# A change to a kernel

A Trainium2 kernel in raw Bass. Each change is traced through the code before it is run; then its result is given, and at the end why.

## The inputs

From the reference program:

~~~python
kernel_name = 'mk_gnn_ffn_d1_gnn_r8_1b2186'
_drawn_inputs = setup_inputs
def setup_inputs(seed: int=0):
    np.random.seed(seed)
    _w = jnp.asarray
    def _rec_inputs():
        import jax
        import jax.numpy as jnp
        _gk = jax.random.key(seed)
        x = -0.0002117 + 1 * jax.random.normal(jax.random.fold_in(_gk, 1), (6250, 256), jnp.float32)
        src = jax.random.randint(jax.random.fold_in(_gk, 2), (100000,), 0, 6250, jnp.int32)
        dst = jax.random.randint(jax.random.fold_in(_gk, 3), (100000,), 0, 6250, jnp.int32)
        _o = jnp.argsort(dst, stable=True)
        src = src[_o]
        dst = dst[_o]
        return (x, src, dst)
    x, src, dst = _rec_inputs()
    def _L0_gnn_setup():
        import jax, jax.numpy as jnp
        import numpy as np
        NEG = -1000.0
        SLOPE = 0.01
        N_NODES, N_EDGES, D_IN, D_OUT, N_HEADS = (12500, 200000, 256, 64, 4)
        key = jax.random.key(seed)
        k0, k1, k2, k3, k4 = jax.random.split(key, 5)
        h = jax.random.normal(k0, (N_NODES, D_IN), jnp.float32)
        src = jax.random.randint(k1, (N_EDGES,), 0, N_NODES)
        dst = jax.random.randint(k2, (N_EDGES,), 0, N_NODES)
        W = jax.random.normal(k3, (N_HEADS, D_IN, D_OUT), jnp.float32) / np.sqrt(D_IN)
        att = jax.random.normal(k4, (N_HEADS, 2 * D_OUT), jnp.float32) / np.sqrt(2.0 * D_OUT)
        return {'h': h, 'W': W, 'att': att, 'src': src, 'dst': dst}
    _L0_gnn_all = _L0_gnn_setup()
    _L0_gnn_in = {k: v for k, v in _L0_gnn_all.items() if k in ('W', 'att')}
    del _L0_gnn_all
    def _L0_ffn_setup():
        import jax, jax.numpy as jnp
        import numpy as np
        E = 8
        K = 2
        D = 256
        H = 512
        DOUT = 256
        EPS = 1e-05
        key = jax.random.key(seed)
        ks = jax.random.split(key, 9)
        s = 0.02
        return {'x': jax.random.normal(ks[0], (4, 1024, D), jnp.float32), 'gamma': 1.0 + 0.05 * jax.random.normal(ks[1], (D,), jnp.float32), 'beta': 0.05 * jax.random.normal(ks[2], (D,), jnp.float32), 'Wr': 0.01 * jax.random.normal(ks[3], (D, E), jnp.float32), 'br': jnp.zeros((E,), jnp.float32), 'W1': s * jax.random.normal(ks[4], (E, D, H), jnp.float32), 'b1': s * jax.random.normal(ks[5], (E, H), jnp.float32), 'W2': s * jax.random.normal(ks[6], (E, H, DOUT), jnp.float32), 'b2': s * jax.random.normal(ks[7], (E, DOUT), jnp.float32)}
    _L0_ffn_all = _L0_ffn_setup()
    _L0_ffn_in = {k: v for k, v in _L0_ffn_all.items() if k in ('gamma', 'beta', 'Wr', 'br', 'W1', 'b1', 'W2', 'b2')}
    del _L0_ffn_all
    return {'x': x, 'src': src, 'dst': dst, 'L0_gnn_W': _L0_gnn_in['W'], 'L0_gnn_att': _L0_gnn_in['att'], 'L0_ffn_gamma': _L0_ffn_in['gamma'], 'L0_ffn_beta': _L0_ffn_in['beta'], 'L0_ffn_Wr': _L0_ffn_in['Wr'], 'L0_ffn_br': _L0_ffn_in['br'], 'L0_ffn_W1': _L0_ffn_in['W1'], 'L0_ffn_b1': _L0_ffn_in['b1'], 'L0_ffn_W2': _L0_ffn_in['W2'], 'L0_ffn_b2': _L0_ffn_in['b2']}
def setup_inputs(seed=0):
    import zlib
    import numpy as np
    out = dict(_drawn_inputs(seed))
    spreads = {'L0_ffn_br': (0.0, 0.1)}
    factors = {'L0_ffn_gamma': 6.339, 'L0_ffn_beta': 5.221, 'L0_ffn_b1': 8.0, 'L0_ffn_b2': 4.402}
    for name, (base, spread) in spreads.items():
        noise = np.random.default_rng([zlib.crc32(name.encode()), seed]).standard_normal(out[name].shape)
        drawn = base * np.exp(spread * noise) if base else spread * noise
        out[name] = jnp.asarray(drawn.astype(out[name].dtype))
    for name, factor in factors.items():
        out[name] = (out[name] * factor).astype(out[name].dtype)
    return out
~~~

## The kernel

This version passes the check below. Parts that the changes do not touch are left out, as marked.

~~~python
from contextlib import ExitStack
import concourse.bass as bass
from concourse import mybir
P = 128
F32 = mybir.dt.float32
I32 = mybir.dt.int32
ALU = mybir.AluOpType
ACT = mybir.ActivationFunctionType
AX_X = mybir.AxisListType.X
DVE_ONLY = (mybir.EngineType.DVE,)
PE_ONLY = (mybir.EngineType.PE,)
WHY_IN_RANGE = "the table is clamped on the chip to the buffer's range"
N_NODES, N_EDGES = 6250, 100000
D = 256
HEADS, HD = 4, 64
HB = HD + 1
ROW = HEADS * HB + HEADS
E, TOPK, HID = 8, 2, 512
NT = -(-N_NODES // P) + 1
NP = NT * P
PAD_ROW = (NT - 1) * P
ET = -(-N_EDGES // P)
PAD_DST = 8191
SB = 32
NB = -(-(ET + NT - 2) // SB)
NB += NB % 2
STEPS = NB * SB
SJ = -(-(STEPS + 1) // P)
# ... lines 29 to 36 left out
    def __init__(self, eng, sem, base=0):
        self.eng, self.sem, self.base, self.n = eng, sem, base, 0
# ... lines 39 to 45 left out
    def sb(self, name, shape, dt=F32):
        return self.ctx.enter_context(self.nc.sbuf_tensor(name, shape, dt))
    def ps(self, name, shape):
        return self.ctx.enter_context(self.nc.psum_tensor(name, shape, F32))
    def sem(self, name):
        return self.ctx.enter_context(self.nc.semaphore(name))
    def sems(self, name, n):
        return [self.sem(f"{name}{i}") for i in range(n)]
def constants_phase(nc, K):
    with ExitStack() as ctx:
# ... lines 56 to 59 left out
        def _(pool):
            link = Chain(pool, made)
            link(nc.gpsimd.memset(K["ident"][:], 0.0))
            link(nc.gpsimd.affine_select(out=K["ident"][:], in_=K["ident"][:], compare_op=ALU.not_equal, fill=1.0,
# ... lines 64 to 68 left out
            link(nc.gpsimd.memset(K["ones"][:], 1.0))
            link(nc.gpsimd.memset(K["eps"][:], EPS))
def step_table_phase(nc, K, dram, src, dst):
    CH = ET // 2
    with ExitStack() as ctx:
# ... lines 74 to 102 left out
        def _(sp):
# ... lines 104 to 117 left out
            sp.dma_start(K["step_node"][:], n_dram[0:STEPS + SB].rearrange("(a s) -> a s", a=1)).then_inc(idx_in, 16)
# ... lines 119 to 122 left out
            for o, name in enumerate(("reset_fwd", "reset_bwd")):
                for h in range(HEADS):
                    sp.dma_start(K[name][h * SB:(h + 1) * SB],
                                 flag_dram[o, 0:STEPS].rearrange("(b k) i -> k b i", k=SB)).then_inc(rep_in, 16)
# ... lines 127 to 129 left out
        def _(pool):
# ... lines 131 to 147 left out
        def _(pe):
            pe.wait_ge(row_done, 1)
            for a in range(2):
                for c in range(2):
                    mm = nc.tensor.matmul(pb[:, 2 * a + c, 0:CH], K["ones"][0:1, :], row[0:1, a, c * CH:(c + 1) * CH],
                                          start=True, stop=True)
            mm.then_inc(bc_done, 1)
            pe.wait_ge(flags_done, 1)
            for n in range(2 * SJ):
# ... lines 157 to 159 left out
                nc.tensor.transpose(pt[:, n % 2, 0:P], source[:, n // 2, :], K["ident"][:]).then_inc(turned, 1)
        @block.vector
        def _(dve):
# ... lines 163 to 169 left out
            link(v.tensor_scalar(row[0:1, 1, :], row[0:1, 1, :], 1.0, None, ALU.add))
            link(v.tensor_tensor_scan(row[0:1, 0, :], one_row[:], row[0:1, 1, :], 0.0, ALU.mult, ALU.add))
# ... lines 172 to 177 left out
            for j in range(SJ):
                link(v.tensor_scalar(junk[:], cb[:, 0], s_col[:, j:j + 1], 0.0, ALU.is_le, ALU.add,
                                     accum_out=e_col[:, j:j + 1]))
            link(v.tensor_scalar(e_col[:], e_col[:], float(ET - 1), None, ALU.min))
            for j in range(SJ):
                link(v.scalar_tensor_tensor(out=junk[:], in0=iota_e[:], scalar=e_col[:, j:j + 1], in1=cb[:, 1],
                                            op0=ALU.is_equal, op1=ALU.mult, accum_out=d_col[:, j:j + 1]))
            link(v.tensor_tensor(n_col[:], s_col[:], d_col[:], ALU.subtract))
            link(v.tensor_scalar(n_col[:], n_col[:], float(NT - 1), 0.0, ALU.min, ALU.max))
            link(v.tensor_scalar(base_col[:], n_col[:], float(P), None, ALU.mult))
# ... lines 188 to 196 left out
            link(v.tensor_scalar(same[:], same[:], 1.0, BIG, ALU.subtract, ALU.mult))
# ... lines 198 to 204 left out
def chain_table_phase(nc, K):
    with ExitStack() as ctx:
        m = Mem(nc, ctx)
        first = m.sb("first_loc", [1, NB])
# ... lines 209 to 212 left out
        def _(pe):
            pe.wait_ge(first_done, 1)
            nc.tensor.matmul(pf[:, 0:NB], K["ones"][0:1, :], first[:], start=True, stop=True).then_inc(f_bc, 1)
        @block.vector
        def _(dve):
            v = nc.vector
            link = Chain(dve, dch)
            v.tensor_copy(first[:], K["loc_dst"][0:1, 0:STEPS].rearrange("a (b k) -> a b k", k=SB)[:, :, 0]
# ... lines 221 to 225 left out
            link(v.tensor_scalar(K["first_node"][:], pf[:, 0:NB], K["iota_col"][:, 0:1], None, ALU.is_equal))
def mean_and_rstd(nc, dve, link, stats, mean, rstd, tmp, var_ready, std_ready, n):
# ... lines 228 to 230 left out
    link(v.tensor_tensor(mean, me, mo, ALU.add))
    link(v.tensor_scalar(mean, mean, 0.5, None, ALU.mult))
    link(v.tensor_tensor(tmp, me, mo, ALU.subtract))
    link(v.tensor_tensor(tmp, tmp, tmp, ALU.mult))
    link(v.tensor_scalar(tmp, tmp, D / 4.0, None, ALU.mult))
    link(v.tensor_tensor(tmp, tmp, half[:, :, 0, 2], ALU.add))
    link(v.tensor_tensor(tmp, tmp, half[:, :, 1, 2], ALU.add))
    v.tensor_scalar(rstd, tmp, 1.0 / D, None, ALU.mult).then_inc(var_ready, 1)
    dve.wait_ge(std_ready, n)
    link(v.reciprocal(rstd, rstd))
def node_phase(nc, K, dram, x, W, att):
    ZC = HEADS * HD
    CHUNKS = 5
    TC = NT // CHUNKS
    with ExitStack() as ctx:
# ... lines 246 to 254 left out
        t_ps, z_ps, a_ps = m.ps("t_ps", [P, 2, 512]), m.ps("z_ps", [P, 2, 512]), m.ps("a_ps", [P, 512])
# ... lines 256 to 262 left out
        def _(sp):
# ... lines 264 to 271 left out
            with sp.Fori(0, NT // 2) as i:
                for u in range(2):
                    sp.wait_ge(z_copied, i * 2 + (u + 1))
                    sp.dma_start(dram["z_table"][bass.ds((i * 2 + u) * P, P), :], zrow[:, u, :]
# ... lines 276 to 279 left out
        def _(pe):
            pe.sem_inc(xn_free, 2)
            pe.wait_ge(w_s, 16 * (HEADS + 1))
            pe.wait_ge(K["setup"], 1)
            nc.tensor.matmul(a_ps[:], K["ones"][0:1, :], att_in[:], start=True, stop=True).then_inc(att_bc, 1)
            pe.wait_ge(w_ready, 1)
            with pe.Fori(0, NT // 2) as i:
                for u in range(2):
                    pe.wait_ge(xn_done, i * 2 + (u + 1))
                    for k in range(2):
                        mm = nc.tensor.transpose(t_ps[:, u, k * P:(k + 1) * P], xn[:, u, k * P:(k + 1) * P],
                                                 K["ident"][:])
                    mm.then_inc(xt_done, 1)
                    pe.wait_ge(xt_copied, i * 2 + (u + 1))
                    pe.wait_ge(z_free, i * 2 + (u + 1))
                    for k in range(2):
                        mm = nc.tensor.matmul(z_ps[:, u, 0:ZC + 2 * HEADS], xT[:, u, k, :], w_all[:, k, :],
                                              start=(k == 0), stop=(k == 1))
                    mm.then_inc(z_done, 1)
        @block.scalar
        def _(act):
            act.wait_ge(var_ready, 1)
            nc.scalar.activation(rstd[:], rstd[:], ACT.Sqrt, bias=K["eps"][:, 0:1]).then_inc(std_ready, 1)
            with act.Fori(0, NT // 2) as i:
                for u in range(2):
                    act.wait_ge(xt_done, i * 2 + (u + 1))
                    act.wait_ge(z_free, i * 2 + (u + 1))
                    nc.scalar.copy(xT[:, u].rearrange("p k n -> p (k n)"), t_ps[:, u, 0:2 * P]).then_inc(xt_copied, 1)
        @block.vector
        def _(dve):
            v = nc.vector
            link = Chain(dve, dch)
            dve.sem_inc(z_free, 2)
            link(v.memset(zrow[:], 1.0))
            link(v.memset(K["acc"][:], 0.0))
            dve.sem_inc(K["setup"], 1)
            dve.wait_ge(att_bc, 1)
            a4 = a_ps[:].rearrange("p (h o f) -> p o h f", h=HEADS, o=2)
            for k in range(2):
                link(v.tensor_copy(w_all[:, k, 0:ZC].rearrange("p (h f) -> p h f", h=HEADS), w_in[:, k]))
                for o in range(2):
                    link(v.tensor_tensor(prod[:, k, o], w_in[:, k], a4[:, o], ALU.mult))
                    link(v.tensor_reduce(w_all[:, k, ZC + o * HEADS:ZC + (o + 1) * HEADS], prod[:, k, o], AX_X,
                                         ALU.add))
            dve.sem_inc(w_ready, 1)
            for c in range(CHUNKS):
                dve.wait_ge(x_in[c], 16)
                with dve.Fori(c * TC, (c + 1) * TC) as t:
                    v.bn_stats(stats[:, bass.ds(t, 1), :].rearrange("p a c -> p (a c)"),
                               xr[:, bass.ds(t, 1), :].rearrange("p a c -> p (a c)")).then_inc(stats_done, 1)
            dve.wait_ge(stats_done, NT)
            mean_and_rstd(nc, dve, link, stats[:], mean[:], rstd[:], tmp[:], var_ready, std_ready, 1)
            def normalise(t, u, count):
                dve.wait_ge(xt_done, count) if count is not None else None
                v.tensor_scalar(xn[:, u], xr[:, bass.ds(t, 1), :].rearrange("p a c -> p (a c)"),
                                mean[:, bass.ds(t, 1)], rstd[:, bass.ds(t, 1)],
                                ALU.subtract, ALU.mult).then_inc(xn_done, 1)
            v.tensor_scalar(xn[:, 0], xr[:, 0, :], mean[:, 0:1], rstd[:, 0:1], ALU.subtract, ALU.mult
                            ).then_inc(xn_done, 1)
            v.tensor_scalar(xn[:, 1], xr[:, 1, :], mean[:, 1:2], rstd[:, 1:2], ALU.subtract, ALU.mult
                            ).then_inc(xn_done, 1)
            def take_rows(t, u, i):
# ... lines 342 to 344 left out
                v.tensor_copy(zrow[:, u, 0:HEADS * HB].rearrange("p (h f) -> p h f", h=HEADS)[:, :, 0:HD],
                              z_ps[:, u, 0:ZC].rearrange("p (h f) -> p h f", h=HEADS)).then_inc(zch, 1)
                v.tensor_copy(zrow[:, u, HEADS * HB:], z_ps[:, u, ZC:ZC + HEADS]).then_inc(zch, 1)
                v.tensor_copy(K["ed"][:, bass.ds(t, 1), :].rearrange("p a h -> p (a h)"),
                              z_ps[:, u, ZC + HEADS:ZC + 2 * HEADS]).then_inc(z_free, 1)
                dve.wait_ge(zch, t * 2 + 2)
                dve.sem_inc(z_copied, 1)
# ... lines 352 to 361 left out
def lasting(nc, ctx):
    m = Mem(nc, ctx)
    return {
        "ident": m.sb("ident", [P, P]), "iota_row": m.sb("iota_row", [P, P]), "iota_col": m.sb("iota_col", [P, 1]),
        "ones": m.sb("ones", [P, P]), "eps": m.sb("eps", [P, 1]), "setup": m.sem("setup"),
        "acc": m.sb("acc", [P, NT, HEADS * HB]),
    }
def graph_tables(nc, ctx):
    m = Mem(nc, ctx)
    return {
        "step_node": m.sb("step_node", [1, STEPS + SB], I32),
        "loc_dst": m.sb("loc_dst", [P, SP]),
        "src_idx": m.sb("src_idx", [P, SP], I32),
        "reset_fwd": m.sb("reset_fwd", [P, NB, P]),
        "reset_bwd": m.sb("reset_bwd", [P, NB, P]),
        "whole": m.sb("whole", [P, 2, NB]),
        "goes_on": m.sb("goes_on", [1, NB]), "first_node": m.sb("first_node", [P, NB]),
        "ed": m.sb("ed", [P, NT, HEADS]),
    }
def expert_buffers(nc, ctx):
    m = Mem(nc, ctx)
    return {
        "w1": m.sb("w1_all", [P, 2, E * HID]), "w2": m.sb("w2_all", [P, 4, E * D]),
        "b1": m.sb("b1_all", [P, E * HID]), "b2": m.sb("b2_all", [P, E * D]), "weights_in": m.sem("weights_in"),
        "tile_expert": m.sb("tile_expert", [1, ST_ + 2], I32), "slot_w": m.sb("slot_w", [ST_ + 2, P]),
        "xn_now": m.sb("xn_now", [P, 2, D]),
    }
def edge_phase(nc, K, dram):
# ... lines 390 to 395 stand in the diff
        onehot = m.sb("onehot", [P, 2, SB, P])
        onehot_t = m.sb("onehot_t", [P, 2, 4, P])
        idx = m.sb("edge_idx", [P, 2, SB], I32)
        sc, sc2 = m.sb("scores", [P, HEADS, SB]), m.sb("scores2", [P, HEADS, SB])
        fwd, bwd, top = m.sb("fwd", [P, P]), m.sb("bwd", [P, P]), m.sb("top", [P, P])
        ends = m.sb("chain_in", [1, 2, 2, HK])
        chain = m.sb("chain_max", [1, 2, HK])
        enter = m.sb("chain_enter", [1, 2, P])
        init = m.sb("chain_init", [P, 2])
        mx4, dl4, g4 = m.sb("mx4", [1, HEADS]), m.sb("dl4", [1, HEADS]), m.sb("g4", [1, HEADS])
# ... lines 406 to 412 stand in the diff
        issuing = m.sem("edge_gathers_issuing")
        oh_built, oh_free, oht_ps, oht_sb, oht_free = (m.sem("oh_built"), m.sem("oh_free"), m.sem("oht_ps"),
                                                       m.sem("oht_sb"), m.sem("oht_free"))
        ed_done, dch = m.sem("ed_done"), m.sem("dve_edge")
        sc_ready, sc_turned, ends_ready, ends_turned = (m.sem("sc_ready"), m.sem("sc_turned"), m.sem("ends_ready"),
                                                        m.sem("ends_turned"))
        chain_ready, init_done, dl_ready, g_done, enter_ready = (m.sem("chain_ready"), m.sem("init_done"), m.sem("dl_ready"),
                                                    m.sem("g_done"), m.sem("enter_ready"))
# ... lines 421 to 426 stand in the diff
        @block.gpsimd
        def _(pool):
            pool.sem_inc(rows_free, 2)
            with pool.Fori(0, NB // 2) as i:
                for u in range(2):
                    pool.wait_ge(rows_free, i * 2 + (u + 1))
                    nc.gpsimd.tensor_copy(idx[:, u], K["src_idx"][:, bass.ds(i * (2 * SB) + u * SB, SB)]
                                          ).then_inc(idx_c, 1)
                    pool.wait_ge(idx_c, i * 2 + (u + 1))
                    pool.sem_inc(issuing, 1)
                    for k in range(SB):
                        nc.gpsimd.indirect_dma_start(
                            out=rows[:, u, k, :], out_offset=None, in_=dram["z_table"],
                            in_offset=bass.IndirectOffsetOnAxis(ap=idx[:, u, k:k + 1], axis=0)
                        ).then_inc(gath[u], 16)
        @block.tensor
        def _(pe):
# ... lines 444 to 496 stand in the diff
                for g in groups:
                    act.wait_ge(oht_ps, b * G4 + (g + 1))
                    act.wait_ge(ed_done, b * G4 + (g - 1)) if not isinstance(b, int) else (
                        act.wait_ge(ed_done, g - 1) if g >= 2 else None)
                    nc.scalar.copy(onehot_t[:, g % 2].rearrange("p q n -> p (q n)"), t_ps[:, g % 2, :]
                                   ).then_inc(oht_sb, 1)
            copy_turned(0, range(G4))
# ... lines 504 to 516 stand in the diff
            PER = 26
            def build_onehots(b, u, groups):
                for g in groups:
                    loc = K["loc_dst"][:, bass.ds(b * SB + g * 8, 8)]
                    v.tensor_tensor(onehot[:, u, g * 8:(g + 1) * 8, :],
                                    loc.unsqueeze(2).broadcast_to([P, 8, P]),
                                    K["iota_row"][:].unsqueeze(1).broadcast_to([P, 8, P]),
                                    ALU.is_equal).then_inc(oh_built, 1)
            start = Chain(dve, dch)
            start(v.memset(ends[:], -BIG))
            dve.sem_inc(acc_done, 1)
            build_onehots(0, 0, range(S8))
            with dve.Fori(0, NB // 2) as i:
                for u in range(2):
                    b = i * 2 + u
                    link = Chain(dve, dch, i * (2 * PER) + (u * PER + 1))
                    link(v.tensor_copy(whole_now[:], K["whole"][:, :, bass.ds(b, 1)].rearrange("p o b -> p (o b)")))
                    dve.wait_ge(ed_done, b * G4 + G4)
                    dve.wait_ge(gath[u], i * (16 * SB) + 16 * SB)
                    es = rows[:, u, :, HEADS * HB:ROW].rearrange("p k h -> p h k")
                    link(v.tensor_tensor(sc2[:], ed_ps[:, 0:P].rearrange("p (k h) -> p h k", h=HEADS), es, ALU.add))
                    link(v.scalar_tensor_tensor(out=sc[:], in0=sc2[:], scalar=SLOPE, in1=sc2[:], op0=ALU.mult,
# ... lines 539 to 552 stand in the diff
                            ends[0:1, o].rearrange("a x (h k) -> a (x h) k", h=HEADS)[:, :, 1 - o:1 - o + SB],
                            small[0:1, 2 * o * P:(2 * o + 2) * P].rearrange("a (x k) -> a x k", k=SB)))
                    v.tensor_tensor_scan(chain[0:1, 0], ends[0:1, 0, 1], ends[0:1, 0, 0], -BIG, ALU.add, ALU.max
                                         ).then_inc(chain_ready, 1)
                    v.tensor_tensor_scan(chain[0:1, 1, ::-1], ends[0:1, 1, 1, ::-1], ends[0:1, 1, 0, ::-1], -BIG,
                                         ALU.add, ALU.max).then_inc(chain_ready, 1)
                    dve.wait_ge(chain_ready, b * 2 + 2)
                    for o in range(2):
                        v.tensor_copy(heads(enter[0:1, o]), heads(chain[0:1, o])[:, :, o:o + SB]
                                      ).then_inc(enter_ready, 1)
                    carry = heads(ends[0:1, 0, 0])[:, :, 0]
                    link(v.tensor_tensor(mx4[:], carry, heads(chain[0:1, 1])[:, :, 0], ALU.max))
                    link(v.tensor_tensor(dl4[:], carry, mx4[:], ALU.subtract))
# ... lines 566 to 572 stand in the diff
                    link.n += 1
                    link(v.tensor_tensor_scan(bwd[:, ::-1], rb, e_ps[:, 0:P][:, ::-1], init[:, 1:2], ALU.add, ALU.max))
                    dve.wait_ge(g_done, b + 1)
                    v.tensor_scalar(g4[:], g4[:], 1.0, None, ALU.subtract).then_inc(gm_ready, 1)
                    link(v.tensor_tensor(top[:], fwd[:], bwd[:], ALU.max))
                    v.tensor_tensor(top[:], e_ps[:, 0:P], top[:], ALU.subtract).then_inc(x_ready, 1)
                    dve.wait_ge(gm_bc, b + 1)
                    link(v.tensor_scalar(node_scale[:], small[:, 0:HEADS], K["first_node"][:, bass.ds(b, 1)], 1.0,
                                         ALU.mult, ALU.add))
# ... lines 582 to 616 stand in the diff
    NR = NT * E
    KT = TOPK * NT
    acc, table = K["acc"], dram["slot_table"]
    with ExitStack() as ctx:
        m = Mem(nc, ctx)
        xin = m.sb("x_chunk", [P, 2, TC, D])
        stats, mean, rstd, tmp = (m.sb("stats2", [P, NT, 6]), m.sb("mean2", [P, NT]), m.sb("rstd2", [P, NT]),
                                  m.sb("ln_tmp2", [P, NT]))
        den, den2 = m.sb("den", [P, NT, HEADS]), m.sb("den2", [P, NT, HEADS])
        att = m.sb("att_out", [P, 2, D])
        gam, bet, br_b = m.sb("gamma_b", [P, D]), m.sb("beta_b", [P, D]), m.sb("br_b", [P, E])
        wr = m.sb("wr", [P, 2, E])
        xT = m.sb("xT2", [P, 2, 2, P])
        lg, lg2 = m.sb("logits", [P, NT, E]), m.sb("logits2", [P, NT, E])
        iota_e, valid = m.sb("iota_expert", [P, E]), m.sb("valid", [P, NT])
        tok_f, tok_i = m.sb("token_f", [P, NT]), m.sb("token_i", [P, NT], I32)
        best, which = m.sb("best", [P, TOPK, NT]), m.sb("which", [P, TOPK, NT])
# ... lines 634 to 641 left out
        before = m.sb("before", [P, P])
# ... lines 643 to 646 left out
        t_ps, l_ps, r_ps = m.ps("t2_ps", [P, 2, 512]), m.ps("l_ps", [P, 2, 512]), m.ps("r_ps", [P, 4, 512])
# ... lines 648 to 657 left out
        def tile(t):
            return acc[:, bass.ds(t, 1), 0:D].rearrange("p a f -> p (a f)")
        @block.sync
        def _(sp):
# ... lines 662 to 664 left out
            for o, a in ((gam, gamma), (bet, beta), (br_b, br)):
                sp.dma_start(o[:], a.rearrange("(o d) -> o d", o=1).broadcast_to([P, a.shape[0]])
# ... lines 667 to 675 left out
            for c in range(CHUNKS):
                sp.wait_ge(x_used, (c + 1) * TC)
                sp.dma_start(out[c * TC * P:(c + 1) * TC * P, :].rearrange("(t p) d -> p t d", p=P),
                             acc[:, c * TC:(c + 1) * TC, 0:D]).then_inc(x1_out, 16)
            with sp.Fori(0, NT // 2) as i:
                for u in range(2):
                    sp.wait_ge(norm_c, i * 2 + (u + 1))
                    sp.dma_start(dram["xn"][bass.ds((i * 2 + u) * P, P), :], M["xn_now"][:, u]).then_inc(xn_out[u], 16)
# ... lines 684 to 688 left out
        def _(pool):
# ... lines 690 to 694 left out
            pool.sem_inc(made, 1)
# ... lines 696 to 702 left out
            link(g.affine_select(out=before[:], in_=K["ones"][:], compare_op=ALU.is_gt, fill=0.0, base=0,
                                 pattern=[[1, P]], channel_multiplier=-1))
            pool.sem_inc(made, 1)
            pool.wait_ge(pay_done, 1)
            pool.wait_ge(blank_out, 16)
            def scatter_pair(i):
                for u in range(2):
                    if not isinstance(i, int):
                        pool.wait_ge(scat[u], i * (16 * TOPK))
                    g.tensor_copy(pay_now[:, u].rearrange("p k c -> p (k c)"),
                                  pay[:, bass.ds(i * 2 + u, 1)].rearrange("p a k c -> p (a k c)")).then_inc(now_c, 1)
                    g.tensor_copy(pos_now[:, u], pos_i[:, bass.ds(i * 2 + u, 1)].rearrange("p a k -> p (a k)")
                                  ).then_inc(now_c, 1)
                    pool.wait_ge(now_c, i * 4 + (2 * u + 2))
                    pool.sem_inc(issuing, 1)
# ... lines 718 to 727 left out
        def _(pe):
            pe.wait_ge(small_in, 64)
            with pe.Fori(0, NT // 2) as i:
                for u in range(2):
                    pe.wait_ge(norm_c, i * 2 + (u + 1))
                    for k in range(2):
                        mm = nc.tensor.transpose(t_ps[:, u, k * P:(k + 1) * P], M["xn_now"][:, u, k * P:(k + 1) * P],
                                                 K["ident"][:])
                    mm.then_inc(xt_done, 1)
                    pe.wait_ge(xt_cp, i * 2 + (u + 1))
                    pe.wait_ge(l_free, i * 2 + (u + 1))
                    for k in range(2):
                        mm = nc.tensor.matmul(l_ps[:, u, 0:E], xT[:, u, k, :], wr[:, k, :], start=(k == 0),
                                              stop=(k == 1))
                    mm.then_inc(l_done, 1)
            pe.wait_ge(oh_done, 1)
            pe.wait_ge(made, 2)
            for k in range(TOPK):
                rhs = oh[:, k].rearrange("p t e -> p (t e)")
                nc.tensor.matmul(r_ps[:, k, 0:NR], before[:], rhs, start=True, stop=True)
                mm = nc.tensor.matmul(r_ps[:, 2 + k, 0:NR], K["ones"][:], rhs, start=True, stop=True)
            mm.then_inc(r_done, 1)
        @block.scalar
        def _(act):
# ... lines 752 to 757 left out
            act.dma_start(M["b1"][:], b1.rearrange("(o e) h -> o (e h)", o=1).broadcast_to([P, E * HID])
                          ).then_inc(w_in, 16)
            act.dma_start(M["b2"][:], b2.rearrange("(o e) h -> o (e h)", o=1).broadcast_to([P, E * D])
# ... lines 761 to 764 left out
            with act.Fori(0, NT // 2) as i:
                for u in range(2):
                    act.wait_ge(xt_done, i * 2 + (u + 1))
                    act.wait_ge(l_free, i * 2 + (u + 1))
                    nc.scalar.copy(xT[:, u].rearrange("p k n -> p (k n)"), t_ps[:, u, 0:2 * P]).then_inc(xt_cp, 1)
# ... lines 770 to 773 left out
        def _(dve):
            v = nc.vector
            link = Chain(dve, dch)
            dve.sem_inc(l_free, 2)
            d_in = acc[:].rearrange("p t (h f) -> p t h f", h=HEADS)[:, :, :, HD]
            link(v.tensor_scalar(den2[:], d_in, 0.0, None, ALU.is_le))
            link(v.tensor_tensor(den[:], d_in, den2[:], ALU.add))
            link(v.reciprocal(den[:], den[:]))
            for c in range(CHUNKS):
                dve.wait_ge(x_in[c % 2], 16 * (c // 2 + 1))
                with dve.Fori(0, TC) as i:
                    t = i + c * TC
                    a = acc[:, bass.ds(t, 1), :].rearrange("p a (h f) -> p (a h) f", h=HEADS)
                    v.tensor_tensor(att[:, 0].rearrange("p (h f) -> p h f", h=HEADS), a[:, :, 0:HD],
                                    den[:, bass.ds(t, 1), :].rearrange("p a h -> p (a h)").unsqueeze(2)
                                    .broadcast_to([P, HEADS, HD]), ALU.mult).then_inc(ach, 1)
                    dve.wait_ge(ach, t + 1)
                    v.tensor_tensor(tile(t), att[:, 0], xin[:, c % 2, bass.ds(i, 1), :].rearrange("p a d -> p (a d)"),
                                    ALU.add).then_inc(x_used, 1)
                    dve.wait_ge(x_used, t + 1)
                    v.bn_stats(stats[:, bass.ds(t, 1), :].rearrange("p a c -> p (a c)"), tile(t)).then_inc(st_done, 1)
# ... lines 795 to 797 left out
            with dve.Fori(0, NT) as t:
                v.tensor_scalar(tile(t), tile(t), mean[:, bass.ds(t, 1)], rstd[:, bass.ds(t, 1)],
                                ALU.subtract, ALU.mult).then_inc(ach, 1)
                dve.wait_ge(ach, t + (NT + 1))
                v.bn_stats(stats[:, bass.ds(t, 1), :].rearrange("p a c -> p (a c)"), tile(t)).then_inc(st_done, 1)
# ... lines 803 to 805 left out
            def normalise(t, u):
                xn = M["xn_now"][:, u]
                v.tensor_scalar(xn, tile(t), mean[:, bass.ds(t, 1)], rstd[:, bass.ds(t, 1)],
                                ALU.subtract, ALU.mult).then_inc(ach, 1)
                dve.wait_ge(ach, t * 2 + (2 * NT + 1))
                v.tensor_tensor(xn, xn, gam[:], ALU.mult).then_inc(ach, 1)
                dve.wait_ge(ach, t * 2 + (2 * NT + 2))
                v.tensor_tensor(xn, xn, bet[:], ALU.add).then_inc(norm_c, 1)
            def take_logits(t, u):
                dve.wait_ge(l_done, t + 1)
                v.tensor_tensor(lg[:, bass.ds(t, 1), :].rearrange("p a e -> p (a e)"), l_ps[:, u, 0:E], br_b[:],
                                ALU.add).then_inc(l_free, 1)
# ... lines 818 to 828 left out
            ie = iota_e[:].unsqueeze(1).broadcast_to([P, NT, E])
            link(v.tensor_scalar(valid[:], tok_f[:], float(N_NODES), None, ALU.is_lt))
            for k in range(TOPK):
                src_l = (lg, lg2)[k]
                bk, wk = best[:, k].unsqueeze(2), which[:, k].unsqueeze(2)
                link(v.tensor_reduce(best[:, k], src_l[:], AX_X, ALU.max))
                link(v.tensor_tensor(cand[:], src_l[:], bk.broadcast_to([P, NT, E]), ALU.is_equal))
                link(v.tensor_scalar(cand[:], cand[:], 1.0, -float(E), ALU.subtract, ALU.mult))
                link(v.tensor_tensor(cand[:], cand[:], ie, ALU.add))
                link(v.tensor_reduce(which[:, k], cand[:], AX_X, ALU.min))
                link(v.tensor_tensor(oh[:, k], ie, wk.broadcast_to([P, NT, E]), ALU.is_equal))
                if k == 0:
                    link(v.tensor_scalar(cand[:], oh[:, 0], -BIG, None, ALU.mult))
                    link(v.tensor_tensor(lg2[:], lg[:], cand[:], ALU.add))
                link(v.tensor_tensor(oh[:, k], oh[:, k], valid[:].unsqueeze(2).broadcast_to([P, NT, E]), ALU.mult))
            dve.sem_inc(oh_done, 1)
            v.tensor_tensor(wgt[:, 1, :], best[:, 1, :], best[:, 0, :], ALU.subtract).then_inc(ex_in, 1)
            dve.wait_ge(ex_out, 1)
            link(v.tensor_scalar(wgt[:, 0, :], wgt[:, 1, :], 1.0, None, ALU.add))
            link(v.reciprocal(wgt[:, 0, :], wgt[:, 0, :]))
            link(v.tensor_tensor(wgt[:, 1, :], wgt[:, 1, :], wgt[:, 0, :], ALU.mult))
# ... lines 850 to 854 left out
            link(v.tensor_tensor_scan(inc[:].rearrange(fl), keep[:].rearrange(fl), tot[:].rearrange(fl), 0.0,
                                      ALU.mult, ALU.add))
            link(v.tensor_tensor(gt[:], inc[:, :, KT - 1:KT].broadcast_to([P, E, ST_]),
                                 jt[:].unsqueeze(1).broadcast_to([P, E, ST_]), ALU.is_gt))
            link(v.tensor_reduce(ntl[:], gt[:], AX_X, ALU.add))
            link(v.tensor_tensor_scan(ctl[:], K["ones"][:, 0:E], ntl[:], 0.0, ALU.mult, ALU.add))
            link(v.tensor_tensor(base[:], ctl[:], ntl[:], ALU.subtract))
            link(v.tensor_scalar(base[:], base[:], float(P), None, ALU.mult))
            link(v.tensor_tensor(inc[:], inc[:], tot[:], ALU.subtract))
            link(v.tensor_tensor(inc[:], inc[:], base[:].unsqueeze(2).broadcast_to([P, E, KT]), ALU.add))
            for k in range(TOPK):
                link(v.tensor_tensor(rank[:, k], r_ps[:, k, 0:NR].rearrange("p (t e) -> p t e", e=E),
                                     inc[:, :, k * NT:(k + 1) * NT].rearrange("p e t -> p t e"), ALU.add))
            link(v.tensor_tensor(rank[:], rank[:], oh[:], ALU.mult))
            link(v.tensor_reduce(pos[:], rank[:], AX_X, ALU.add))
            link(v.tensor_scalar(tmp[:], valid[:], 0.0, None, ALU.is_equal))
            link(v.tensor_scalar(mean[:], tok_f[:], float((ST_ + 2) * P - (NT - 2) * P), None, ALU.add))
            link(v.tensor_tensor(mean[:], mean[:], tmp[:], ALU.mult))
            link(v.tensor_scalar(tmp[:], tmp[:], 2.0 * P, None, ALU.mult))
            for k in range(TOPK):
                if k:
                    link(v.tensor_tensor(mean[:], mean[:], tmp[:], ALU.add))
                link(v.tensor_tensor(pos_i[:, :, k], pos[:, k], mean[:], ALU.add))
                link(v.tensor_copy(pay[:, :, k, 0], tok_i[:]))
                link(v.tensor_copy(pay[:, :, k, 1].bitcast(F32), wgt[:, k]))
            dve.sem_inc(pay_done, 1)
            link(v.tensor_tensor(exp_f[:], ctl[0:1].unsqueeze(1).broadcast_to([1, ST_ + 2, E]),
                                 jrow[:].unsqueeze(2).broadcast_to([1, ST_ + 2, E]), ALU.is_le))
            link(v.tensor_reduce(exp_s[:], exp_f[:], AX_X, ALU.add))
            link(v.tensor_scalar(M["tile_expert"][:], exp_s[:], float(E - 1), None, ALU.min))
def expert_phase(nc, K, M, dram, out):
    table = dram["slot_table"]
    with ExitStack() as ctx:
# ... lines 888 to 894 left out
        x_ps, h_ps, t_ps, y_ps = (m.ps("x_ps", [P, 1, 512]), m.ps("h_ps", [P, 2, 512]), m.ps("ht_ps", [P, 2, 512]),
# ... lines 896 to 907 left out
        def _(sp):
# ... lines 909 to 911 left out
        def _(pool):
            g = nc.gpsimd
            def gather(t, u, n):
                g.tensor_copy(g_idx[:, u:u + 1], tok[:, bass.ds(t, 1)]).then_inc(ic, 1)
                pool.wait_ge(ic, n + 1)
                pool.sem_inc(issuing, 1)
# ... lines 918 to 923 left out
            def pair(i):
                for u in range(2):
# ... lines 926 to 930 left out
                    pool.sem_inc(y_free, 1)
                    g.tensor_copy(s_idx[:, u:u + 1], tok[:, bass.ds(i * 2 + u, 1)]).then_inc(ic, 1)
                    pool.wait_ge(ic, i * 4 + (2 * u + 4))
                    pool.sem_inc(issuing, 1)
                    g.indirect_dma_start(out=out, in_=ysb[:, u], in_offset=None, compute_op=ALU.add,
# ... lines 936 to 944 left out
        def _(pe):
            ident = K["ident"][:]
            pe.wait_ge(rawf_done, 1)
            n = ST_ + 2
            nc.tensor.transpose(s_ps[:, 0:n], rawf[:], ident[0:n, 0:n])
            nc.tensor.transpose(s_ps[:, P:P + n], M["slot_w"][0:n, :], ident[0:n, 0:n]).then_inc(s_t, 1)
            def turn_x(u, i, t):
# ... lines 952 to 954 left out
                for k in range(2):
                    mm = nc.tensor.transpose(x_ps[:, 0, k * P:(k + 1) * P], xg[:, u, k * P:(k + 1) * P], ident)
                mm.then_inc(xt_done, 1)
            def up(u, t, e):
                pe.wait_ge(xt_cp, t + 1)
                for k in range(2):
                    mm = nc.tensor.matmul(h_ps[:, u, :], xT[:, u, k, :],
                                          M["w1"][:, k, bass.ds(e * HID, HID)], start=(k == 0), stop=(k == 1))
                mm.then_inc(h_done, 1)
            def turn_h(u, t):
                pe.wait_ge(hg_done, t + 1)
                for k in range(4):
                    mm = nc.tensor.transpose(t_ps[:, u, k * P:(k + 1) * P], hg[:, u, k * P:(k + 1) * P], ident)
                mm.then_inc(ht_done, 1)
            def down(u, t, e):
                pe.wait_ge(ht_cp, t + 1)
                for k in range(4):
                    mm = nc.tensor.matmul(y_ps[:, u, 0:D], hT[:, u, k, :], M["w2"][:, k, bass.ds(e * D, D)],
                                          start=(k == 0), stop=(k == 3))
                mm.then_inc(y_done, 1)
            def experts(t, n):
                return nc.values_load_multi_w_load_instructions(
                    M["tile_expert"][0:1, bass.ds(t, n)], engines=PE_ONLY, min_val=0, max_val=E - 1,
                    skip_runtime_bounds_check_because=WHY_IN_RANGE)[1]
# ... lines 979 to 992 left out
        def _(act):
# ... lines 994 to 1005 left out
        def _(dve):
            v = nc.vector
            link = Chain(dve, dch)
            dve.sem_inc(y_free, 1)
            dve.sem_inc(y_ps_free, 2)
            dve.sem_inc(hb_done, 1)
# ... lines 1012 to 1017 left out
            dve.sem_inc(ready, 1)
            dve.wait_ge(M["weights_in"], 16 * 8)
            def experts(t, n):
                return nc.values_load_multi_w_load_instructions(
                    M["tile_expert"][0:1, bass.ds(t, n)], engines=DVE_ONLY, min_val=0, max_val=E - 1,
                    skip_runtime_bounds_check_because=WHY_IN_RANGE)[1]
            def bias_h(u, t, e):
                dve.wait_ge(h_done, t + 1)
                v.tensor_tensor(hb[:, u], h_ps[:, u, :], M["b1"][:, bass.ds(e * HID, HID)], ALU.add
                                ).then_inc(hb_done, 1)
            bias_h(0, 0, experts(0, 1)[0])
            with dve.Fori(0, ST_ // 2) as i:
                ex = experts(i * 2, 3)
                for u in range(2):
                    t = i * 2 + u
                    dve.wait_ge(ht_done, t + 1)
                    v.tensor_copy(hT[:, u].rearrange("p k n -> p (k n)"), t_ps[:, u, :]).then_inc(ht_cp, 1)
# ... lines 1035 to 1037 left out
                    v.tensor_tensor(ysb[:, u], y_ps[:, u, 0:D], M["b2"][:, bass.ds(ex[u] * D, D)], ALU.add
                                    ).then_inc(y_ps_free, 1)
                    dve.wait_ge(y_ps_free, t + 3)
                    v.tensor_scalar(ysb[:, u], ysb[:, u], wgt[:, bass.ds(t, 1)], None, ALU.mult).then_inc(ysb_done, 1)
def build(nc, x, src, dst, W, att, gamma, beta, Wr, br, W1, b1, W2, b2, out):
# ... lines 1043 to 1050 left out
    with ExitStack() as ctx:
        K = lasting(nc, ctx)
# ... lines 1053 to 1059 left out
        M = expert_buffers(nc, ctx)
# ... lines 1061 to 1086 left out
~~~

## The check

Each version is built for the chip and then run in the instruction-level simulator with its race detector on. The run must end, and the outputs must be finite and agree with the reference within bounds. A version can fail by a data race, a semaphore race, a deadlock, NaN or inf, wrong values, a read of memory that it has not written, or a refusal by the build. The simulator fills memory that was never written with NaN and refuses most reads of bytes that still belong to an earlier tile.

## Change 1, to the kernel above

~~~diff
--- before.py
+++ after.py
@@ -390,6 +390,7 @@
     G4 = SB // 4
     S8 = SB // 8
     HK = HEADS * (SB + 1)
+    Y = 4
     with ExitStack() as ctx:
         m = Mem(nc, ctx)
         rows = m.sb("edge_rows", [P, 2, SB, ROW])
@@ -406,7 +407,7 @@
         node_scale = m.sb("node_scale", [P, HEADS])
         whole_now = m.sb("whole_now", [P, 2])
         wt = m.sb("weights", [P, 2, HEADS, SB])
-        y = m.sb("weighted", [P, 2, HEADS * HB])
+        y = m.sb("weighted", [P, Y, HEADS * HB])
         t_ps, ed_ps, e_ps = m.ps("oh_ps", [P, 2, 512]), m.ps("ed_ps", [P, 512]), m.ps("e_ps", [P, 512])
         small, out_ps = m.ps("small_ps", [P, 512]), m.ps("out_ps", [P, 2, 512])
         gath, rows_free, idx_c = m.sems("gathered", 2), m.sem("rows_free"), m.sem("idx_copied")
@@ -421,6 +422,7 @@
         gm_ready, gm_bc, x_ready, x_turned, w_done = (m.sem("gm_ready"), m.sem("gm_bc"), m.sem("x_ready"),
                                                       m.sem("x_turned"), m.sem("w_done"))
         y_ready, mm_done, acc_done = m.sem("y_ready"), m.sem("mm_done"), m.sem("acc_done")
+        sums_ok = m.sem("sums_ok")
         block = ctx.enter_context(nc.Block())
         def heads(ap):
             return ap.rearrange("a (h k) -> a h k", h=HEADS)
@@ -444,53 +446,65 @@
             ident = K["ident"][:]
             pe.sem_inc(oht_free, 2)
             pe.sem_inc(oh_free, 2)
-            def turn_onehots(b, u, groups):
-                for g in groups:
-                    pe.wait_ge(oh_built, b * S8 + (g // 2 + 1))
-                    for q in range(4):
-                        mm = nc.tensor.transpose(t_ps[:, g % 2, q * P:(q + 1) * P], onehot[:, u, g * 4 + q, :], ident)
-                    mm.then_inc(oht_ps, 1)
-                    if g % 2 == 0:
-                        _, node = nc.values_load_multi_w_load_instructions(
-                            K["step_node"][0:1, bass.ds(b * SB + g * 4, 8)], engines=PE_ONLY, min_val=0,
-                            max_val=NT - 1, skip_runtime_bounds_check_because=WHY_IN_RANGE)
-                    pe.wait_ge(oht_sb, b * G4 + (g + 1))
-                    for q in range(4):
-                        k = g * 4 + q
-                        mm = nc.tensor.matmul(ed_ps[:, k * HEADS:(k + 1) * HEADS], onehot_t[:, g % 2, q, :],
-                                              K["ed"][:, bass.ds(node[k % 8], 1), :].rearrange("p a h -> p (a h)"),
-                                              start=True, stop=True)
-                    mm.then_inc(ed_done, 1)
-            turn_onehots(0, 0, range(G4))
+            def turn_group(b, u, g):
+                pe.wait_ge(oh_built, b * S8 + (g // 2 + 1))
+                for q in range(4):
+                    mm = nc.tensor.transpose(t_ps[:, g % 2, q * P:(q + 1) * P], onehot[:, u, g * 4 + q, :], ident)
+                mm.then_inc(oht_ps, 1)
+            def dst_scores(b, g, node):
+                pe.wait_ge(oht_sb, b * G4 + (g + 1))
+                for q in range(4):
+                    k = g * 4 + q
+                    mm = nc.tensor.matmul(ed_ps[:, k * HEADS:(k + 1) * HEADS], onehot_t[:, g % 2, q, :],
+                                          K["ed"][:, bass.ds(node[k % 8], 1), :].rearrange("p a h -> p (a h)"),
+                                          start=True, stop=True)
+                mm.then_inc(ed_done, 1)
+            def nodes_of(b, g):
+                return nc.values_load_multi_w_load_instructions(
+                    K["step_node"][0:1, bass.ds(b * SB + g * 4, 8)], engines=PE_ONLY, min_val=0,
+                    max_val=NT - 1, skip_runtime_bounds_check_because=WHY_IN_RANGE)[1]
+            pe.sem_inc(mm_done, Y)
+            node = None
+            for g in range(G4):
+                turn_group(0, 0, g)
+                if g % 2 == 0:
+                    node = nodes_of(0, g)
+                dst_scores(0, g, node)
             with pe.Fori(0, NB // 2) as i:
                 for u in range(2):
                     b = i * 2 + u
                     pe.wait_ge(sc_ready, b + 1)
                     nc.tensor.transpose(e_ps[:, 0:P], sc[:].rearrange("p h k -> p (h k)"), ident).then_inc(sc_turned, 1)
-                    turn_onehots(b + 1, 1 - u, range(0, 2))
                     pe.wait_ge(ends_ready, b * 2 + 2)
                     for o, col in enumerate((fwd[:, P - 1:P], bwd[:, 0:1])):
                         nc.tensor.transpose(small[0:1, 2 * o * P:(2 * o + 1) * P], col, ident)
                         mm = nc.tensor.transpose(small[0:1, (2 * o + 1) * P:(2 * o + 2) * P], whole_now[:, o:o + 1],
                                                  ident)
                     mm.then_inc(ends_turned, 1)
-                    turn_onehots(b + 1, 1 - u, range(2, 6))
                     pe.wait_ge(enter_ready, b * 2 + 2)
                     for o in range(2):
-                        mm = nc.tensor.matmul(small[:, o:o + 1], enter[0:1, o],
-                                              K["ones"][0:1, 0:1], start=True, stop=True)
+                        mm = nc.tensor.matmul(small[:, o:o + 1], enter[0:1, o], K["ones"][0:1, 0:1], start=True,
+                                              stop=True)
                     mm.then_inc(init_done, 1)
-                    turn_onehots(b + 1, 1 - u, range(6, 8))
                     pe.wait_ge(gm_ready, b + 1)
                     nc.tensor.matmul(small[:, 0:HEADS], K["ones"][0:1, :], g4[:], start=True, stop=True
                                      ).then_inc(gm_bc, 1)
                     pe.wait_ge(x_ready, b + 1)
                     nc.tensor.transpose(e_ps[:, 0:P], top[:], ident).then_inc(x_turned, 1)
-                    for k in range(SB):
-                        pe.wait_ge(y_ready, b * SB + (k + 1))
-                        mm = nc.tensor.matmul(out_ps[:, k % 2, 0:HEADS * HB], onehot[:, u, k, :], y[:, k % 2],
-                                              start=True, stop=True)
-                        mm.then_inc(mm_done, 1)
+                    for g in range(G4):
+                        for q in range(4):
+                            k = g * 4 + q
+                            pe.wait_ge(y_ready, b * SB + (k + 1))
+                            if k:
+                                pe.wait_ge(sums_ok, b * SB + k)
+                            nc.tensor.matmul(out_ps[:, u, 0:HEADS * HB], onehot[:, u, k, :], y[:, k % Y],
+                                             start=(k == 0), stop=True, skip_group_check=True).then_inc(mm_done, 1)
+                        if g:
+                            dst_scores(b + 1, g - 1, node)
+                        if g % 2 == 0:
+                            node = nodes_of(b + 1, g)
+                        turn_group(b + 1, 1 - u, g)
+                    dst_scores(b + 1, G4 - 1, node)
         @block.scalar
         def _(act):
             def copy_turned(b, groups):
@@ -504,13 +518,12 @@
             with act.Fori(0, NB // 2) as i:
                 for u in range(2):
                     b = i * 2 + u
-                    copy_turned(b + 1, range(0, 6))
                     act.wait_ge(dl_ready, b + 1)
                     nc.scalar.activation(g4[:], dl4[:], ACT.Exp).then_inc(g_done, 1)
-                    copy_turned(b + 1, range(6, 8))
                     act.wait_ge(x_turned, b + 1)
                     nc.scalar.activation(wt[:, u].rearrange("p h k -> p (h k)"), e_ps[:, 0:P], ACT.Exp
                                          ).then_inc(w_done, 1)
+                    copy_turned(b + 1, range(G4))
         @block.vector
         def _(dve):
             v = nc.vector
@@ -539,14 +552,12 @@
                                                 op1=ALU.max))
                     link(v.tensor_scalar(sc2[:], sc[:], 0.0, NEG, ALU.is_equal, ALU.mult))
                     v.tensor_tensor(sc[:], sc[:], sc2[:], ALU.add).then_inc(sc_ready, 1)
-                    build_onehots(b + 1, 1 - u, range(0, 1))
                     dve.wait_ge(sc_turned, b + 1)
                     rf = K["reset_fwd"][:, bass.ds(b, 1), :].rearrange("p a i -> p (a i)")
                     rb = K["reset_bwd"][:, bass.ds(b, 1), :].rearrange("p a i -> p (a i)")
                     v.tensor_tensor_scan(fwd[:], rf, e_ps[:, 0:P], -BIG, ALU.add, ALU.max).then_inc(ends_ready, 1)
                     v.tensor_tensor_scan(bwd[:, ::-1], rb, e_ps[:, 0:P][:, ::-1],
                                          -BIG, ALU.add, ALU.max).then_inc(ends_ready, 1)
-                    build_onehots(b + 1, 1 - u, range(1, 3))
                     dve.wait_ge(ends_turned, b + 1)
                     for o in range(2):
                         link(v.tensor_copy(
@@ -566,7 +577,6 @@
                     v.tensor_scalar(dl4[:], dl4[:], K["goes_on"][:, bass.ds(b, 1)], None, ALU.mult
                                     ).then_inc(dl_ready, 1)
                     link(v.tensor_copy(carry, heads(chain[0:1, 0])[:, :, SB]))
-                    build_onehots(b + 1, 1 - u, range(3, 4))
                     dve.wait_ge(init_done, b + 1)
                     link(v.tensor_copy(init[:], small[:, 0:2]))
                     v.tensor_tensor_scan(fwd[:], rf, e_ps[:, 0:P], init[:, 0:1], ALU.add, ALU.max).then_inc(dch, 1)
@@ -582,35 +592,45 @@
                     dve.wait_ge(w_done, b + 1)
                     for k in range(SB + 1):
                         if k < SB:
-                            v.tensor_tensor(y[:, k % 2].rearrange("p (h f) -> p h f", h=HEADS),
+                            dve.wait_ge(mm_done, b * SB + (k + 1))
+                            v.tensor_tensor(y[:, k % Y].rearrange("p (h f) -> p h f", h=HEADS),
                                             rows[:, u, k, 0:HEADS * HB].rearrange("p (h f) -> p h f", h=HEADS),
                                             wt[:, u, :, k:k + 1].broadcast_to([P, HEADS, HB]), ALU.mult
                                             ).then_inc(y_ready, 1)
+                        j = k - 1
+                        if j >= 0 and j % 8 == 0 or k == 0:
+                            first = max(j, 0)
+                            if k == 0 or j:
+                                _, nodes = nc.values_load_multi_w_load_instructions(
+                                    K["step_node"][0:1, bass.ds(b * SB + first, 9)], engines=DVE_ONLY, min_val=0,
+                                    max_val=NT - 1, skip_runtime_bounds_check_because=WHY_IN_RANGE)
+                        sums = K["acc"][:, bass.ds(nodes[max(j, 0) % 8], 1), :]
+                        flat = sums.rearrange("p a f -> p (a f)")
+                        if k == 0:
+                            dve.wait_ge(acc_done, b + 1)
+                            link(v.tensor_tensor(sums.rearrange("p a (h f) -> p (a h) f", h=HEADS),
+                                                 sums.rearrange("p a (h f) -> p (a h) f", h=HEADS),
+                                                 node_scale[:].unsqueeze(2).broadcast_to([P, HEADS, HB]), ALU.mult))
+                        elif k < SB:
+                            with dve.If(nodes[j % 8] != nodes[j % 8 + 1]):
+                                dve.wait_ge(mm_done, b * SB + (j + 1 + Y))
+                                v.tensor_tensor(flat, out_ps[:, u, 0:HEADS * HB], flat, ALU.add)
+                                dve.drain()
+                                v.memset(out_ps[:, u, 0:HEADS * HB], 0.0)
+                                dve.drain().then_inc(sums_ok, 1)
+                            with dve.Else():
+                                dve.sem_inc(sums_ok, 1)
+                        else:
+                            dve.wait_ge(mm_done, b * SB + (SB + Y))
+                            v.tensor_tensor(flat, out_ps[:, u, 0:HEADS * HB], flat, ALU.add).then_inc(acc_done, 1)
+                            dve.sem_inc(sums_ok, 1)
+                            dve.sem_inc(rows_free, 1)
                         if k % 8 == 0 and k < SB:
-                            nodes_before = nodes if k else None
-                            _, nodes = nc.values_load_multi_w_load_instructions(
-                                K["step_node"][0:1, bass.ds(b * SB + k, 8)], engines=DVE_ONLY, min_val=0,
-                                max_val=NT - 1, skip_runtime_bounds_check_because=WHY_IN_RANGE)
-                        if k == 0:
-                            dve.wait_ge(acc_done, b * SB + 1)
-                            a = K["acc"][:, bass.ds(nodes[0], 1), :].rearrange("p a (h f) -> p (a h) f", h=HEADS)
-                            link(v.tensor_tensor(a, a, node_scale[:].unsqueeze(2).broadcast_to([P, HEADS, HB]),
-                                                 ALU.mult))
-                        else:
-                            j = k - 1
-                            node = (nodes_before if k % 8 == 0 and k < SB else nodes)[j % 8]
-                            dve.wait_ge(mm_done, b * SB + k)
-                            if j:
-                                dve.wait_ge(acc_done, b * SB + (j + 1))
-                            a = K["acc"][:, bass.ds(node, 1), :].rearrange("p a f -> p (a f)")
-                            v.tensor_tensor(a, out_ps[:, j % 2, 0:HEADS * HB], a, ALU.add).then_inc(acc_done, 1)
-                        if k == SB - 1:
-                            dve.wait_ge(y_ready, b * SB + SB)
-                            dve.sem_inc(rows_free, 1)
+                            build_onehots(b + 1, 1 - u, range(k // 8, k // 8 + 1))
                     while link.n < PER:
                         link.n += 1
                         dve.sem_inc(dch, 1)
-            dve.wait_ge(acc_done, STEPS + 1)
+            dve.wait_ge(acc_done, NB + 1)
 def token_phase(nc, K, M, dram, x, gamma, beta, Wr, br, W1, b1, W2, b2, out):
     CHUNKS = 10
     TC = NT // CHUNKS
~~~

### Trace

**Step 1. The hunks.**
1. `Y = 4` is a new constant.
2. `y` grows from two to four slots, adding 2·260·4 = 2080 B per partition.
3. `sums_ok` is a new semaphore.
4. PE: `turn_onehots` is split into `turn_group`, `dst_scores` and `nodes_of`. `mm_done` is pre-raised by Y. The next block's turns move into the output loop. `out_ps` is indexed by `u`, with `start=(k == 0)`.
5. ACT: all eight copies of the next block follow the weight `Exp`.
6. DVE: three hunks remove `build_onehots` calls from the scan part.
7. DVE output loop: nine nodes are loaded at a time, an `If`/`Else` flushes `out_ps`, and `acc_done` counts blocks. The one-hot builds move here, and the last wait becomes `NB + 1`.

**Step 2. Space.** NT = 50, and ET = 782 gives NB = 26 and STEPS = 832. Lasting buffers: 52000 + 3·512 + 8 = 53544 B. Graph tables: `step_node` 3456, the resets 26624, the small ones 1216, and `loc_dst` with `src_idx`. SP is on a left-out line; 896 columns would give 7168 B, for 38464 in all. Edge phase: `rows` 67584, `onehot` 32768, `onehot_t` 4096, idx and scores 1280, fwd/bwd/top 1536, ends/chain/enter 4192, small ones 80, `wt` 1024, `y` 4160, which is 116720. The sum is 208728 B against about 208 KiB, so about 4 KB is spare. Whether the left-out lines of `build` hold anything else alive cannot be seen. The printed buffers fit. PSUM stays at 2+1+1+1+2 = 7 banks.

**Step 3. Do the `y` slots get overwritten early?** DVE waits `mm_done >= b*SB + (k + 1)` before writing `y[:, k % Y]`. With the pre-raise of 4, block 0 k=0..3 pass with no matmul done. At k=4 the wait is 5, which is matmul 0 finished, the last reader of slot 0. At block 1 k=0 the wait is 33, which is 29 matmuls, so matmul 28 (slot 0) is finished. 32 divides by 4, so slots carry on across blocks. The increments sit on the matmuls themselves, which the Trainium skill's PSUM page calls a completion signal.

**Step 4. Does each matmul meet a settled bank?** PE waits `sums_ok >= b*SB + k` for k ≥ 1. DVE raises it once at each k=1..31 and once at k=32, so 32 per block. In block 0, matmul 1 needs 1, which comes from DVE k=1 (j=0). If nodes differ, DVE waits `mm_done >= j + 1 + Y` = 5, matmul 0 done; then it adds, drains, memsets, and the second drain gives the increment. Matmul 31 needs 31, the increment at k=31. In block 1, matmul 1 needs 33. PE is thus held off the bank during the read and the memset. On the `Else` path no engine other than PE touches the bank.

**Step 5. Can a later `sem_inc` overtake the drain's increment?** DVE k=5 takes the `If` and k=6 the `Else`. If the k=6 increment landed first, matmul 5 would start during the memset. The PSUM page says a drain waits for the engine to go fully idle and names it as the place for a standalone barrier's increment. The later `dve.sem_inc` follows it in DVE's own stream, so a drain that holds the stream keeps the counts in order. This remains the most delicate ordering.

**Step 6. The early `sums_ok` at k=32.** `dve.sem_inc(sums_ok, 1)` follows the last add without waiting for it. The first matmul using that value is in block b+1, in bank 1-u, so it cannot touch the add's bank. Bank u comes back at block b+2, k=0, which needs `y_ready`. DVE reaches that only after block b+1's `acc_done >= b + 2`, the block-b add's own completion. This is ordered.

**Step 7. Accumulation bits.** Matmul k=0 has `start=True` on [128, 260]: it clears the bank's bits, sets these columns and overwrites. Later ones have `start=False` and add. After a flush the memset leaves the bits set, as the PSUM page says of VectorE writes, so the next matmul adds onto 0.0. The memset is fp32, legal in PSUM. The add has one PSUM and one SBUF input. No unwritten byte is read.

**Step 8. Node indices.** k=0 loads steps 0..8; k=1 has j=0 and skips the load. At k=8, j=7 compares `nodes[7]` with `nodes[8]`. k=9 loads 8..16, k=17 loads 16..24, k=25 loads 24..32. At k=32 `nodes[7]` is step 31. The furthest read is 25·32+32 = 832, inside STEPS+SB = 864. Each flush adds a run of equal nodes to that node's `acc`, the same sum as before. The scaling of the first node comes before any add, closed by its `link`.

**Step 9. Order on `acc`.** The adds inside the `If` are drained. The last add raises `acc_done`: 1 from the start, then one per block. Block b waits `b + 1`; the end waits `NB + 1` = 27, which is 1 + 26. Counts agree. `rows_free` rises after `mm_done >= b*SB + 36`, so every `y` multiply has been read, hence completed.

**Step 10. One-hots.** At block b, k=0, 8, 16, 24 DVE builds groups into `onehot[:, 1 - u]`. Its previous readers are block b-1's matmuls, all waited for at that block's k=32, and transposes before them. For block 0 nothing has read slot 1. PE's `turn_group(b + 1, 1 - u, g)` waits for group g//2, built at k = 8·(g//2) ≤ 4g.

**Step 11. Deadlock?** After matmuls 4g..4g+3, PE does `dst_scores(g-1)`, needing ACT's copy g-1, then turns g. ACT has passed the block's `Exp` by then, because `y` needed `w_done`. ACT copy g needs `ed_done` only through g-2. DVE's flush at k=4g+4 needs matmul 4g+3, issued before those turns. DVE's next block needs all eight `ed_done`, the last from `dst_scores(b + 1, G4 - 1, node)` before PE's next wait. No cycle appears.

**Step 12. `t_ps`, `ed_ps` and node registers on PE.** Turn g follows `dst_scores(g-1)`, which waited for copy g-1, so bank g%2 is already copied. `ed_ps` of block b was read before `sc_ready`, and PE writes it later. At g=2, `dst_scores(1)` uses nodes 4..7 before `nodes_of(2)` replaces them. The last index is 26·32+24+8 = 864, at the bound.

**Step 13. Removed builds in the scan.** They carried no waits. Each pair around them keeps its own wait: `sc_turned`, `ends_turned`, `init_done`. The number of `link` calls per block is unchanged, so PER = 26 still pads correctly.

**Step 14. Weighing.** No count, slot or bank disagrees. The riskiest access is the memset of `out_ps[:, u]` beside the next matmul, closed by `dve.drain().then_inc(sums_ok, 1)` against `pe.wait_ge(sums_ok, b * SB + k)`. What remains is how the checker orders a drain against plain `sem_inc` calls, and the thin space. The forecast is a pass.

Verdict before the run: it passes the check (chance of passing: 77 in 100).

### Result

The version passed the check.

## Why change 1 passed

A near version failed with a semaphore race:

~~~text
SemaphoreRace: DVE (I-3208) increments semaphore 170:sums_ok from 16 to 17 and is not ordered after PE (I-1631)'s wait for it >= 16, which can be met by DVE (I-3155) (incremented it to 16) and also by this update: on hardware the wait may pass after either.
~~~

From that version to this one:

~~~diff
--- before.py
+++ after.py
@@ -617,5 +617,6 @@
                                 v.tensor_tensor(flat, out_ps[:, u, 0:HEADS * HB], flat, ALU.add)
                                 dve.drain()
-                                v.memset(out_ps[:, u, 0:HEADS * HB], 0.0).then_inc(sums_ok, 1)
+                                v.memset(out_ps[:, u, 0:HEADS * HB], 0.0)
+                                dve.drain().then_inc(sums_ok, 1)
                             with dve.Else():
                                 dve.sem_inc(sums_ok, 1)
~~~

The weakest point is the hand-over of `out_ps[:, u, 0:HEADS * HB]` from DVE back to PE after a node boundary. PE adds step k only after `pe.wait_ge(sums_ok, b * SB + k)`, and DVE must first have read the sum and zeroed it.

The near version put the increment on the memset. In the branch without a flush, `dve.sem_inc(sums_ok, 1)` is a bare increment that does not wait for the memset. The message says PE's wait for 16 can be met by I-3155 (15 to 16) or by I-3208. Likely I-3155 is the memset and I-3208 the `Else` increment of the next step: a flush would first wait for PE's matmul, which is ordered after that PE wait. The `y` wait does not help, since at k=17 it asks only for matmul 13.

The passing version ends the flush with `dve.drain().then_inc(sums_ok, 1)`. The rule comes from the message (one wait, two increments that can meet it) and the Trainium skill's PSUM page: sequencer increments wait for dispatch, not completion, while a drain waits for an idle engine. The pass bears out that a following `sem_inc` then does not overtake it.

On a chip. No chip run of this version is shown, and a pass in the simulator leaves that open.

The trace in hindsight. Step 5 decided it: its k=5 flush and k=6 `Else` are the near version's race in small numbers, and it closed on the drain. The pass settles step 14's doubt about how the checker orders the drain against plain increments, and step 2's doubt about space.

Step 1 is false in "three hunks remove `build_onehots` calls": two hunks remove three calls. Nothing later rests on it. Step 12 is false in "The last index is 26·32+24+8 = 864": eight values from 856 end at index 863, and 864 is the end of the slice and the width of `step_node`, so the read still fits.

These numbers recount: 208728 B, matmul 28 behind the wait for 33, 32 increments of `sums_ok` per block, and `NB + 1` = 27. Step 2 rested on a guessed 896 columns for SP and on unseen lines of `build`.

To carry over. When one semaphore is raised in one branch by an engine instruction and in the other by a bare `sem_inc`, check that the bare increment cannot land first. A drain carrying the first increment closes that.
